# A change to a kernel

A Trainium2 kernel in raw Bass. Each change is traced through the code before it is run; then its result is given, and at the end why.

## The inputs

The reference program's inputs, by name, type and shape:

~~~text
x: float32 [4, 512, 128]
ctx_1024: float32 [4, 77, 128]
itok_BxS_0_1023: int32 [4, 512]
itok_BxS2_0_2047: int32 [4, 77]
mask_Bx1xSxS2_if1: int32 [4, 1, 512, 77]
L0_xattn_W_out: float32 [128, 128]
L0_xattn_b_out: float32 [128]
L0_ffn_W1: float32 [8, 128, 512]
L0_ffn_b1: float32 [8, 512]
L0_ffn_W2: float32 [8, 512, 128]
L0_ffn_b2: float32 [8, 128]
L0_ffn_Wr: float32 [128, 8]
L0_ffn_br: float32 [8]
L1_xattn_W_q: float32 [128, 128]
L1_xattn_b_q: float32 [128]
L1_xattn_W_k: float32 [128, 128]
L1_xattn_b_k: float32 [128]
L1_xattn_W_v: float32 [128, 128]
L1_xattn_b_v: float32 [128]
L1_ffn_router_w: float32 [128, 8]
L1_ffn_router_b: float32 [8]
L1_ffn_sw1: float32 [128, 256]
L1_ffn_sb1: float32 [256]
L1_ffn_sw2: float32 [256, 128]
L1_ffn_sb2: float32 [128]
L1_ffn_rw1: float32 [8, 128, 256]
L1_ffn_rb1: float32 [8, 256]
L1_ffn_rw2: float32 [8, 256, 128]
L1_ffn_rb2: float32 [8, 128]
L2_xattn_q1_w: float32 [128, 128]
L2_xattn_q2_w: float32 [128, 128]
L2_xattn_kv1_w: float32 [256, 128]
L2_xattn_kv2_w: float32 [256, 128]
L2_xattn_proj_w: float32 [128, 128]
L2_xattn_proj_b: float32 [128]
L2_xattn_norm_w: float32 [128]
L2_xattn_lambda_1: float32 [1, 16, 1, 1]
L2_xattn_lambda_2: float32 [1, 16, 1, 1]
L2_ffn_Wg: float32 [128, 8]
L2_ffn_bg: float32 [8]
L2_ffn_W1: float32 [8, 128, 512]
L2_ffn_b1: float32 [8, 512]
L2_ffn_W2: float32 [8, 512, 128]
L2_ffn_b2: float32 [8, 128]
L3_xattn_Wqkv: float32 [384, 128]
L3_xattn_Wout: float32 [128, 128]
L3_xattn_b_out: float32 [128]
L3_xattn_Wgate: float32 [128, 128]
L3_xattn_b_gate: float32 [128]
L3_xattn_gamma: float32 [128]
L3_xattn_beta: float32 [128]
L3_ffn_rms_weight: float32 [128]
L3_ffn_gate_w: float32 [8, 128]
L3_ffn_w1: float32 [8, 448, 128]
L3_ffn_w2: float32 [8, 128, 448]
L3_ffn_w3: float32 [8, 448, 128]
~~~

## The kernel

This version passes the check below. Parts that the changes do not touch are left out, as marked.

~~~python
from contextlib import ExitStack
import numpy as np
import concourse.bass as bass
from concourse import mybir
F32 = mybir.dt.float32
F32R = mybir.dt.float32r
I32 = mybir.dt.int32
ALU = mybir.AluOpType
ACT = mybir.ActivationFunctionType
AX = mybir.AxisListType
P = 128
B, S, K, D = 4, 512, 77, 128
NT = B * S // P
TG = S // P
NG = NT // TG
H, HD = 16, D // 16
RG, HR = 4, 4
E = 8
LN_EPS = 1e-5
# ... lines 20 to 22 left out
NBLK = -(-H * K // P)
BLOCKS = []
# ... lines 25 to 28 left out
VW = HD + 1
NHM = 3 * (NBLK - 1) + BLOCKS[-1][1]
VB = 12
VB_COLUMNS = [min(VB, NHM - i) for i in range(0, NHM, VB)]
# ... lines 33 to 57 left out
def build(nc, x_in, par_in, mask_in, w_in, out):
    ctx = ExitStack()
    def sb(name, shape, dt=F32):
        return ctx.enter_context(nc.sbuf_tensor(name, shape, dt))
    def under(name, widths, skip=()):
        with ExitStack() as freed:
            tensors = []
            for i, n in enumerate(widths):
                if i < len(skip) and skip[i]:
                    freed.enter_context(nc.sbuf_tensor(f"{name}_skip{i}", [P, skip[i]], F32))
                tensors.append(freed.enter_context(nc.sbuf_tensor(f"{name}{i}", [P, n], F32R)))
            return tensors
    def plain_sem(name):
        return ctx.enter_context(nc.semaphore(name))
    roles = {}
    class Signal:
        def __init__(self, role, total):
            sm, base = roles.get(role) or (ctx.enter_context(nc.semaphore(role)), 0)
            self.sem, self.base, self.total = sm, base, total
            roles[role] = (sm, base + total)
        def at(self, n):
            return self.base + n
    def sem(name, total=1):
        return Signal(name, total)
    with ctx:
        X = sb("X", [P, NT, D])
        xn = sb("xn", [P, NT, D])
        x_low = under("x_low", [NT * P])[0]
        xnT = sb("xnT", [P, NT * P])
        x_up = under("x_up", [NT * P])[0]
        qa = sb("qa", [P, NT * P])
        qb = sb("qb", [P, NT * P])
        par = sb("par", [P, NPAR])
        score = sb("score", [P, 3, H, K])
        hT = sb("hT", [P, 2, 4, 512])
        gact = score[:, 0, :, :].rearrange("p h k -> p (h k)")[:, 0:1024].rearrange("p (a n) -> p a n", a=2)
        w_halves_3, x_up_3 = under("gated", [8 * 4 * 112, NT * P], skip=[0, 4 * H * K - 8 * 4 * 112])
        regA = sb("regA", [P, 8192])
        w_halves = under("w_halves", [4 * 512], skip=[4096 + 4 * H * K])[0]
        regB = sb("regB", [P, 11264])
        kb_of = {f"L{i}x": reg[:, at:at + 4 * H * K].rearrange("p (s b h k) -> p s b h k", s=2, b=2, h=H)
                 for i, reg, at in ((0, regB, 4096), (2, regB, 4096), (3, regA, 0))}
        vaug = sb("vaug", [K, B, H + 1, VW])
        vblk = sb("vblk", [P, B, NHM * VW])
# ... lines 102 to 108 stand in the diff
        rstd = sb("rstd", [P, NT])
        vare = sb("vare", [P, NT])
        mhalf = sb("mhalf", [P, NT])
        mx = sb("mx", [P, 3, H])
        rec = sb("rec", [P, 2, H])
        lam = sb("lam", [P, H])
        oc = sb("oc", [P, 2, D])
        oc2 = sb("oc2", [P, 2, D])
        oss = sb("oss", [P, 2])
        osr = sb("osr", [P, 2])
        ocT = sb("ocT", [P, 2, P])
        attT = sb("attT", [P, 2, P])
        fin = sb("fin", [P, 5, D])
        gin = sb("gin", [P, 2, D])
        gdiff = sb("gdiff", [P, 2, D])
# ... lines 124 to 126 left out
        rs = sb("rs", [P, 6, 2 * NT])
        wts = sb("wts", [P, NT, 9])
        ctxn = score[0:K, 0, :, :].rearrange("p h k -> p (h k)")[:, 0:B * D].rearrange("p (b d) -> p b d", b=B)
        PS = ctx.enter_context(nc.psum_tensor("PS", [P, 8, 512], F32))
        def pc(name, rows=P):
            at, n = COLUMN[name]
            return par[0:rows, at:at + n]
        ident = pc("ident")
# ... lines 135 to 141 left out
        v_step = plain_sem("vector_step")
        p_step = plain_sem("pool_step")
# ... lines 144 to 148 left out
            def one(self):
                self.n += 1
                return 1
# ... lines 152 to 172 left out
        def sync_program(sp, last_x_done, x_dones):
# ... lines 174 to 191 left out
                        sp.dma_start(w3[:, e0:e1, :], w_in[f][2][:, e0:e1, :]).then_inc(w_loaded[f][i], 16)
                    sp.dma_start(w2[0:rows, e0:e1, :, :], w_in[f][1][:, e0:e1, :, :]).then_inc(w_loaded[f][i], 16)
            for g in range(NG):
# ... lines 195 to 249 stand in the diff
                for b in range(B):
                    nc.vector.bn_aggr(mv[0:K, b, :], stats[0:K, b, :]).then_inc(v_step, st.one())
                v.wait_ge(v_step, st.n)
                nc.vector.tensor_copy(rs[0:K, 0, 0:B], mv[0:K, 0:B, 1]).then_inc(s_var.sem, 1)
                v.wait_ge(s_rstd.sem, s_rstd.at(1))
                for b in range(B):
                    nc.vector.tensor_scalar(ctxn[:, b, :], pc("ctx", K)[:, b * D:b * D + D], mv[0:K, b, 0:1],
# ... lines 257 to 327 stand in the diff
            rstd_ready = sem("rstd", levels * NG)
            xn_ready = sem("xn", NT)
# ... lines 330 to 333 left out
            def vector(v, st):
                def statistics(level, g):
                    for t in range(TG * g, TG * g + TG):
                        if level == 0:
                            x_ready(v, t)
                            src = X[:, t, :]
                        else:
                            src = xn[:, t, :]
                        if level and second == "rms":
                            nc.vector.scalar_tensor_tensor(fin[:, t % 4, :], src, 1.0, src, ALU.mult, ALU.mult,
                                                                 accum_out=mv[:, t, 1:2]).then_inc(v_step, st.one())
                        else:
                            nc.vector.bn_stats(stats[:, t, :], src).then_inc(v_step, st.one())
                    v.wait_ge(v_step, st.n)
                    if level and second == "rms":
                        nc.vector.tensor_scalar(vare[:, TG * g:TG * g + TG], mv[:, TG * g:TG * g + TG, 1], 1.0 / D,
                                                RMS_EPS, ALU.mult, ALU.add).then_inc(var_ready.sem, 1)
# ... lines 351 to 356 left out
                def apply(level, g):
                    v.wait_ge(rstd_ready.sem, rstd_ready.at(NG * level + g + 1))
                    for t in range(TG * g, TG * g + TG):
                        src = X[:, t, :] if level == 0 else xn[:, t, :]
                        dst = xn[:, t, :] if level == 0 else qa[:, t * D:t * D + D]
# ... lines 362 to 383 left out
            def tensor(pe, route=None):
                for g in range(NG):
                    pe.wait_ge(xn_ready.sem, xn_ready.at(TG * (g + 1)))
                    if g >= 2:
                        read = upper_ready or xT_ready
                        pe.wait_ge(read.sem, read.at(g - 1))
                    for j in range(TG):
                        t = TG * g + j
                        src = xn[:, t, :] if levels == 1 else qa[:, t * D:t * D + D]
                        last = nc.tensor.transpose(PS[:, 4 + g % 2, j * P:j * P + P], src, ident)
                    last.then_inc(xT_psum.sem, 1)
                    if route and g:
                        route(pe, g - 1)
                if route:
                    route(pe, NG - 1)
# ... lines 399 to 415 left out
            def tensor(pe):
                for g in range(NG):
                    pe.wait_ge(xT_ready.sem, xT_ready.at(g + 1))
                    for s in range(n):
                        i = n * g + s
                        if i >= 2:
                            pe.wait_ge(q_used.sem, q_used.at(i - 1))
                        nc.tensor.matmul(PS[:, 6 + i % 2, :], pc(ws[s]), xnT[:, g * 512:g * 512 + 512],
                                         start=True, stop=True).then_inc(q_psum.sem, 1)
# ... lines 425 to 436 left out
            def vector(v, st):
                for g in range(NG):
                    c = slice(g * 512, g * 512 + 512)
                    v.wait_ge(q_psum.sem, q_psum.at(2 * g + 1))
                    nc.vector.tensor_tensor(qa[:, c], PS[:, 6, :], pc("cos"), ALU.mult).then_inc(q_used.sem, 1)
                    v.wait_ge(q_psum.sem, q_psum.at(2 * g + 2))
                    nc.vector.tensor_tensor(qb[:, c], PS[:, 7, :], pc("sin"), ALU.mult).then_inc(q_used.sem, 1)
                    v.wait_ge(q_used.sem, q_used.at(2 * g + 2))
                    nc.vector.tensor_tensor(qa[:, c], qa[:, c], qb[:, c], ALU.add).then_inc(q_ready.sem, 1)
            return dict(tensor=tensor, vector=vector, ready=q_ready, per=1, used=q_used, projections=n)
        def attention_stage(tag, q_ready, q_per, kv):
# ... lines 448 to 483 left out
            def tensor(pe):
                def scores(u):
# ... lines 486 to 491 left out
                    for r in range(RG):
                        last = nc.tensor.matmul(PS[:, r, 0:HR * K], q[s][:, t * P:t * P + P],
                                                kb[:, s, b % 2, HR * r:HR * r + HR, :], start=True, stop=True)
                    last.then_inc(scores_ready.sem, 1)
                def transposes(u):
                    pe.wait_ge(exp_ready.sem, exp_ready.at(u + 1))
                    for i, blocks in enumerate(groups):
# ... lines 499 to 501 left out
                        for j in blocks:
                            w = BLOCKS[j][2]
                            last = nc.tensor.transpose(PS[0:w, 4 + n % 2, (j % 4) * P:(j % 4) * P + P],
                                                       exps_of(u)[:, j * P:j * P + w], ident)
                        last.then_inc(pT_psum.sem, 1)
                def weighted(u):
# ... lines 508 to 510 left out
                    for j, (h0, nh, w) in enumerate(BLOCKS):
# ... lines 512 to 516 left out
                        else:
                            last = nc.tensor.matmul(PS[:, 6, h0 * VW:(h0 + nh) * VW], pT,
                                                    vblk[0:w, b, 3 * j * VW:(3 * j + nh) * VW],
                                                    start=False, stop=j == NBLK - 1)
                    last.then_inc(o_psum.sem, 1)
                def out_transpose(t):
                    pe.wait_ge(o_ready.sem, o_ready.at(t + 1))
                    if t:
                        free = g_in if tag == "L3x" else x_done
                        pe.wait_ge(free.sem, free.at(t))
                    nc.tensor.transpose(PS[:, 7, 0:P], (oc2 if tag == "L2x" else oc)[:, t % 2, :], ident)\
                        .then_inc(oT_psum.sem, 1)
                def out_project(t):
                    pe.wait_ge(oT_ready.sem, oT_ready.at(t + 1))
                    last = nc.tensor.matmul(PS[:, 7, P:2 * P], ocT[:, t % 2, :], pc(f"{tag}_wo"), start=True, stop=True)
                    if tag == "L3x":
                        last = nc.tensor.matmul(PS[:, 7, 2 * P:3 * P], pc("L3x_wo"), ocT[:, t % 2, :],
                                                start=True, stop=True)
                    last.then_inc(y_psum.sem, 1)
                def gate(t):
# ... lines 537 to 543 stand in the diff
                    if u + 2 < units:
                        scores(u + 2)
                    done = after_unit(u)
# ... lines 547 to 554 left out
                    if done is not None and tag == "L3x":
                        gate(done)
            def vector(v, st):
                def maxima(u):
# ... lines 559 to 561 left out
                    dst = score[:, u % 3, :, :]
                    dst4 = dst.rearrange("p (r h) k -> p r h k", r=RG)
                    m = mx[:, u % 3, :]
                    if tag == "L2x":
                        nc.vector.tensor_reduce(m, ps, AX.X, ALU.max).then_inc(v_step, st.one())
                        v.wait_ge(v_step, st.n)
                        nc.vector.tensor_tensor(dst4, ps, m.rearrange("p (r h) -> p r h", r=RG).unsqueeze(3)
                                                .to_broadcast([P, RG, HR, K]), ALU.subtract).then_inc(scores_used.sem, 1)
# ... lines 570 to 577 left out
                    nc.vector.tensor_reduce(m, dst, AX.X, ALU.max).then_inc(to_shift.sem, 1)
                def normalise(u):
# ... lines 580 to 585 left out
                    if tag == "L2x" and s:
                        nc.vector.tensor_tensor(r, r, lam[:, :], ALU.mult).then_inc(v_step, st.one())
# ... lines 588 to 667 left out
            def scalar(a, st):
                def exps(u):
                    ready = scores_used if sets == 2 else shifted
                    a.wait_ge(ready.sem, ready.at(u + 1))
# ... lines 672 to 674 left out
                for u in range(units + sets + (tag == "L3x")):
                    if tag == "L3x" and u >= 2:
                        t = u - 2
                        a.wait_ge(g_in.sem, g_in.at(t + 1))
                        nc.scalar.activation(gin[:, t % 2, :], gin[:, t % 2, :], ACT.Exp, scale=-1.0).then_inc(g_exp.sem, 1)
                    if u < units:
                        for i, blocks in enumerate(groups):
                            n, width = 3 * u + i, len(blocks) * P
# ... lines 683 to 685 left out
                            full = width if blocks[-1] < NBLK - 1 else width - P
                            nc.scalar.activation(hT[:, u % 2, i, 0:full], PS[:, 4 + n % 2, 0:full], ACT.Copy)\
                                .then_inc(*((pT_ready.sem, 1) if full == width else (a_step, st.one())))
                            if full < width:
                                rows = BLOCKS[-1][2]
                                nc.scalar.activation(hT[0:rows, u % 2, i, full:width], PS[0:rows, 4 + n % 2, full:width],
                                                     ACT.Copy).then_inc(pT_ready.sem, 1)
                    if u + 1 < units:
                        exps(u + 1)
            def pool(p, st):
                def spread_keys(b):
# ... lines 697 to 711 stand in the diff
                        if sets == 2 or t > 0:
                            spread_keys(t // TG + 1)
# ... lines 714 to 717 left out
                    if tag == "L2x":
                        p.wait_ge(ss_ready.sem, ss_ready.at(t + 1))
                        nc.gpsimd.tensor_scalar(oss[:, t % 2:t % 2 + 1], oss[:, t % 2:t % 2 + 1], 1.0 / D,
                                                RMS_EPS, ALU.mult, ALU.add).then_inc(p_step, st.one())
                        p.wait_ge(p_step, st.n)
                        nc.gpsimd.tensor_tensor(osr[:, t % 2:t % 2 + 1], oss[:, t % 2:t % 2 + 1], mhalf[:, 0:1],
                                                ALU.pow).then_inc(rms_ready.sem, 1)
            return dict(tensor=tensor, vector=vector, scalar=scalar, pool=pool, x_done=x_done)
        def single_stage(tag, q_ready, kv):
# ... lines 727 to 733 left out
            def tensor(pe):
                def scores(b):
                    pe.wait_ge(q_ready.sem, q_ready.at(b + 1))
                    if b >= 2:
                        pe.wait_ge(shifted.sem, shifted.at(b - 1))
                    for j in range(TG):
                        t = TG * b + j
# ... lines 741 to 746 stand in the diff
                        scores(b + 1)
                    pe.wait_ge(exp_ready.sem, exp_ready.at(b + 1))
                    for j in range(TG):
                        last = nc.tensor.transpose(PS[0:K, 2 + b % 2, j * P:j * P + P], score[:, b % 2, j, :], ident)
                    last.then_inc(pT_psum.sem, 1)
                    pe.wait_ge(pT_ready.sem, pT_ready.at(b + 1))
                    if b >= 2:
                        pe.wait_ge(x_done.sem, x_done.at(TG * (b - 1)))
                    for j in range(TG):
                        last = nc.tensor.matmul(PS[:, 4 + b % 2, j * P:j * P + P], hT[0:K, b % 2, 0, j * P:j * P + P],
                                                v1[:, b, :], start=True, stop=True)
                    last.then_inc(o_psum.sem, 1)
            def vector(v, st):
                def shift(b):
                    v.wait_ge(scores_ready.sem, scores_ready.at(b + 1))
                    ps = PS[:, b % 2, 0:TG * K].rearrange("p (j k) -> p j k", j=TG)
                    m = mx[:, b % 2, 0:TG]
                    nc.vector.tensor_reduce(m, ps, AX.X, ALU.max).then_inc(v_step, st.one())
                    v.wait_ge(v_step, st.n)
                    nc.vector.tensor_tensor(score[:, b % 2, 0:TG, :], ps, m.unsqueeze(2).to_broadcast([P, TG, K]),
                                            ALU.subtract).then_inc(shifted.sem, 1)
                shift(0)
                for b in range(B):
                    if b + 1 < B:
                        shift(b + 1)
                    v.wait_ge(exp_ready.sem, exp_ready.at(b + 1))
                    r = rec[:, b % 2, 0:TG]
                    nc.vector.tensor_reduce(r, score[:, b % 2, 0:TG, :], AX.X, ALU.add).then_inc(v_step, st.one())
                    v.wait_ge(v_step, st.n)
                    nc.vector.reciprocal(r, r).then_inc(v_step, st.one())
                    v.wait_ge(v_step, st.n)
                    v.wait_ge(o_psum.sem, o_psum.at(b + 1))
                    for j in range(TG):
                        t = TG * b + j
                        nc.vector.scalar_tensor_tensor(X[:, t, :], PS[:, 4 + b % 2, j * P:j * P + P], r[:, j:j + 1],
                                                       X[:, t, :], ALU.mult, ALU.add).then_inc(x_done.sem, 1)
            def scalar(a, st):
                def exps(b):
                    a.wait_ge(shifted.sem, shifted.at(b + 1))
                    nc.scalar.activation(score[:, b % 2, 0:TG, :], score[:, b % 2, 0:TG, :], ACT.Exp,
                                         scale=float(D) ** -0.5).then_inc(exp_ready.sem, 1)
# ... lines 788 to 794 left out
        def route_stage(tag, xT_ready):
# ... lines 796 to 807 left out
            def tensor(pe, g):
                pe.wait_ge(xT_ready.sem, xT_ready.at(g + 1))
                for t in range(TG * g, TG * g + TG):
                    last = nc.tensor.matmul(PS[:, 6, t * E:t * E + E], xnT[:, t * P:t * P + P], pc(f"{tag}_wr"),
                                            start=True, stop=True)
                    if t % TG == TG - 1:
                        last.then_inc(logits_psum.sem, 1)
# ... lines 815 to 819 left out
                        nc.tensor.matmul(PS[:, 7, i * P:i * P + P], pc("before"), oh, start=True, stop=True)
# ... lines 821 to 851 left out
            def vector(v, st, middle):
# ... lines 853 to 897 left out
                else:
# ... lines 899 to 928 left out
                    if tag == "L2f":
# ... lines 930 to 935 left out
                        side, step = 0, 1
                        while step < 2 * NT:
                            a, b = rc[:, side, :, :], rc[:, 1 - side, :, :]
                            nc.vector.tensor_copy(b[:, 0:step, :], a[:, 0:step, :]).then_inc(v_step, st.one())
                            nc.vector.tensor_tensor(b[:, step:, :], a[:, step:, :], a[:, 0:2 * NT - step, :], ALU.add).then_inc(v_step, st.one())
                            v.wait_ge(v_step, st.n)
                            side, step = 1 - side, 2 * step
# ... lines 943 to 946 left out
                        nc.vector.tensor_tensor(pos, work, oh12, ALU.mult).then_inc(v_step, st.one())
# ... lines 948 to 953 left out
                        nc.vector.tensor_tensor(work, oh12, both.unsqueeze(2).to_broadcast([P, 2 * NT, E]), ALU.mult).then_inc(v_step, st.one())
# ... lines 955 to 960 left out
                    if tag == "L1f":
                        nc.vector.memset(wts[:, :, E:E + 1], 1.0).then_inc(v_step, st.one())
                        nc.vector.tensor_tensor(wv, pr, eq, ALU.mult).then_inc(w_ready.sem, 1)
                    else:
                        nc.vector.tensor_tensor(w, pr, eq, ALU.mult).then_inc(v_step, st.one())
                        v.wait_ge(v_step, st.n)
                        nc.vector.tensor_tensor(wv, w, over_e(g12), ALU.mult).then_inc(w_ready.sem, 1)
# ... lines 968 to 974 left out
                        other = PS[:, 6 + g % 2, :].rearrange("p (t d) -> p t d", d=D)
                    nc.vector.tensor_tensor(xs, xs, other, ALU.add).then_inc(x_first.sem, 1)
# ... lines 977 to 983 stand in the diff
            w1, w3, w2 = views(tag)
            steps = n_e * NG
# ... lines 986 to 994 left out
            def tensor(pe):
                def hidden(n):
# ... lines 997 to 1003 left out
                    for k in range(chunks):
# ... lines 1005 to 1007 left out
                        for m in range(2 if gated else 1):
                            w_up, w_low = (halves[:, e % 2, m, u, k * rows:(k + 1) * rows] for u in range(2))
                            dst = PS[0:rows, 2 * m + i % banks, :]
                            nc.tensor.matmul(dst, w_up, upper[:, cols], start=True, stop=False)
                            nc.tensor.matmul(dst, w_up, x_low[:, cols], start=False, stop=False)
                            last = nc.tensor.matmul(dst, w_low, upper[:, cols], start=False, stop=True)
                        last.then_inc(h_psum.sem, 1)
                def output(n):
# ... lines 1016 to 1021 left out
                    for j in range(TG):
                        for k in range(chunks):
                            last = nc.tensor.matmul(PS[:, 4 + n % 2, j * P:j * P + P],
                                                    hT[0:rows, n % 2, k, j * P:j * P + P], w2[0:rows, e, k, :],
                                                    start=k == 0, stop=k == chunks - 1)
                    last.then_inc(y_psum.sem, 1)
                nm["tensor"](pe, ro["tensor"])
                hidden(0)
                ro["tensor_counts"](pe)
                for n in range(steps):
                    if n + 1 < steps:
                        hidden(n + 1)
# ... lines 1034 to 1039 stand in the diff
            def scalar(a, st):
                ro["scalar"](a, st)
                for i in range(steps * chunks):
# ... lines 1043 to 1048 stand in the diff
                            a.wait_ge(h_ready.sem, h_ready.at(i - 1))
                        nc.scalar.activation(gact[0:rows, i % 2, :], PS[0:rows, i % 2, :], c["act"]).then_inc(s_ready.sem, 1)
                    else:
# ... lines 1052 to 1054 left out
                        nc.scalar.activation(hT[:, n % 2, k, :], PS[:, i % 4, :], c["act"],
                                             bias=pc(f"{tag}_b1")[:, col:col + 1]).then_inc(h_ready.sem, 1)
            def vector(v, st):
                def gate(n):
                    for k in range(chunks):
                        i = n * chunks + k
                        v.wait_ge(s_ready.sem, s_ready.at(i + 1))
                        if k == 0 and n >= 2:
                            v.wait_ge(y_psum.sem, y_psum.at(n - 1))
                        nc.vector.tensor_tensor(hT[0:rows, n % 2, k, :], gact[0:rows, i % 2, :], PS[0:rows, 2 + i % 2, :],
                                                ALU.mult).then_inc(h_ready.sem, 1)
                ro["vector"](v, st, lambda: gate(0) if gated else None)
                v.wait_ge(ro["w_ready"].sem, ro["w_ready"].at(1))
                for n in range(steps):
                    e, g = n // NG, n % NG
                    if n == 2:
                        v.wait_ge(y_used.sem, y_used.at(2 * TG))
                        if not gated:
                            ro["vector_first"](v)
                        v.wait_ge(x_first.sem, x_first.at(NG))
                    if gated and n + 1 < steps:
                        gate(n + 1)
                    v.wait_ge(y_psum.sem, y_psum.at(n + 1))
                    for j in range(TG):
                        t = TG * g + j
                        if n >= NG:
                            v.wait_ge(y_used.sem, y_used.at(TG * (n - NG) + j + 1))
# ... lines 1082 to 1087 stand in the diff
                    p.wait_ge(h_psum.sem, h_psum.at(chunks * NG * (e - 1)))
                ws = [w1, w3] if gated else [w1]
                for m, w in enumerate(ws):
                    nc.gpsimd.tensor_copy(halves[:, e % 2, m, 0, :], w[:, e, :]).then_inc(p_step, st.one())
                p.wait_ge(p_step, st.n)
                for m, w in enumerate(ws):
                    ins = nc.gpsimd.tensor_tensor(halves[:, e % 2, m, 1, :], w[:, e, :],
                                                  halves[:, e % 2, m, 0, :].bitcast(F32), ALU.subtract)
                    ins.then_inc(*((w_split.sem, 1) if w is ws[-1] else (p_step, st.one())))
                p.wait_ge(p_step, st.n)
            def pool_early(p, st):
                split_weights(p, st, 0)
            def pool(p, st):
                for g in range(NG):
                    p.wait_ge(upper_ready.sem, upper_ready.at(g + 1))
                    p.wait_ge(logits_read.sem, logits_read.at(g + 1))
                    cols = slice(g * 512, g * 512 + 512)
                    nc.gpsimd.tensor_tensor(x_low[:, cols], xnT[:, cols], upper[:, cols].bitcast(F32), ALU.subtract)\
# ... lines 1106 to 1111 stand in the diff
            nc.vector.memset(vaug[:, :, :, HD:VW], 1.0).then_inc(v_step, st.one())
            nc.vector.memset(vaug[:, :, H:H + 1, 0:HD], 0.0).then_inc(v_step, st.one())
            nc.vector.memset(vfull[:, :, 3 * VW:], 0.0).then_inc(v_step, st.one())
            nc.vector.memset(mhalf[:, :], -0.5).then_inc(v_step, st.one())
            v.wait_ge(v_step, st.n)
            v.sem_inc(const_ready, 1)
            v.wait_ge(mask_loaded, 16)
            m = qb[:, 0:NT * K].bitcast(I32).rearrange("p (t k) -> p t k", t=NT)
            nc.vector.tensor_scalar(bound[:, :, :], m, 0, 3.0e38, ALU.not_equal, ALU.mult).then_inc(v_step, st.one())
# ... lines 1121 to 1125 left out
        stages.append(dict(vector=constants_vector, pool=constants_pool))
# ... lines 1127 to 1129 left out
        def tensor_start(pe):
            pe.wait_ge(par_in_1, 16)
        stages.append(dict(tensor=tensor_start))
        def after(sm, base=0):
# ... lines 1134 to 1136 left out
        def add(st):
            stages.append({k: st.get(k) for k in ("tensor", "vector", "scalar", "pool")})
            return st
        x_ready = loaded
# ... lines 1141 to 1159 stand in the diff
            x_ready = after(at["x_done"])
            tag = f"L{layer}f"
            if layer == 3:
# ... lines 1163 to 1169 stand in the diff
            x_ready = after(ff["x_done"], ff["base"])
        final = sem("x_final", NT)
        block = ctx.enter_context(nc.Block())
# ... lines 1173 to 1176 left out
        def _(pe):
            for s in stages:
                if s.get("tensor"):
                    s["tensor"](pe)
        @block.vector
        def _(v):
            st = Steps()
            for s in stages:
                if s.get("vector"):
                    s["vector"](v, st)
            for t in range(NT):
                x_ready(v, t)
                v.sem_inc(final.sem, 1)
# ... lines 1190 to 1202 left out
def bilinear(n_in, n_out):
    scale = n_out / n_in
    inv = 1.0 / scale
    kernel_scale = max(inv, 1.0)
    at = (np.arange(n_out, dtype=np.float64) + 0.5) * inv - 0.5
    x = np.abs(at[None, :] - np.arange(n_in, dtype=np.float64)[:, None]) / kernel_scale
    w = np.maximum(0.0, 1.0 - x)
    total = w.sum(axis=0, keepdims=True)
# ... lines 1211 to 1213 left out
def tables():
    pos = np.arange(128, dtype=np.float64)
    dist = np.abs(pos[None, :] - pos[:, None])
    bias = np.exp(-dist * 0.1) - dist * 0.05
# ... lines 1218 to 1223 left out
    cos = np.cos(ang)[:, d % half].T
    sin = np.sin(ang)[:, d % half].T * np.where(d < half, -1.0, 1.0)[:, None]
    heads = np.arange(P)[:, None] // HD == np.arange(H)[None, :]
    hmask = np.concatenate([(np.arange(P)[:, None] + j * P) // K == h0 + np.arange(min(3, NHM - 3 * j))[None, :]
                            for j, (h0, _, _) in enumerate(BLOCKS)], axis=1)
    wrap = np.arange(K + P)[None, :] % K == np.arange(K)[:, None]
    before = np.arange(P)[:, None] < np.arange(P)[None, :]
    return dict(ident=np.eye(P), heads=heads, headsc=heads * float(HD) ** -0.5, hmask=hmask, wrap=wrap, before=before, ones=np.ones((P, P)), cos=cos, sin=sin, tbias=tb,
                iota=np.tile(np.arange(E), (P, 1)))
# ... lines 1233 to 1244 left out
    ctx = a["ctx_1024"]
# ... lines 1246 to 1250 left out
        ctxT=ctx.transpose(2, 0, 1).reshape(D, B * K), ctx=ctx.transpose(1, 0, 2).reshape(K, B * D),
# ... lines 1252 to 1257 left out
        L2x_k2=kv2[:D].T, L2x_wo=a["L2_xattn_proj_w"].T, L2x_bo=row(a["L2_xattn_proj_b"]),
# ... lines 1259 to 1261 left out
        L3x_v=qkv[2 * D:].T, L3x_wo=a["L3_xattn_Wout"].T, L3x_bo=row(a["L3_xattn_b_out"]),
        L3x_boc=col(a["L3_xattn_b_out"]), L3x_wg=a["L3_xattn_Wgate"].T, L3x_bg=row(a["L3_xattn_b_gate"]),
        L3x_gamma=col(a["L3_xattn_gamma"]), L3x_beta=col(a["L3_xattn_beta"]),
# ... lines 1265 to 1267 left out
    for name, (at, n) in COLUMN.items():
# ... lines 1269 to 1288 left out
    for f, ws in w.items():
# ... lines 1290 to 1299 left out
~~~

## The check

Each version is built for the chip and then run in the instruction-level simulator with its race detector on. The run must end, and the outputs must be finite and agree with the reference within bounds. A version can fail by a data race, a semaphore race, a deadlock, NaN or inf, wrong values, a read of memory that it has not written, or a refusal by the build. The simulator fills memory that was never written with NaN and refuses most reads of bytes that still belong to an earlier tile. The race detector takes semaphore waits and drains, with what follows from them, as order. Queue order serves between TensorE's matmuls and transposes, except in the row-tile case below; on another engine it does not order a compute instruction's write after an earlier compute instruction's read, whatever the distance. It also counts as data races, when nothing orders them, two engines on one PSUM bank and 32-partition quadrant, reads included; two matmuls from different row tiles of one tiling mode into one bank and quadrant; and two Pool instructions in which different Q7 cores both read or both write the same 16 partitions, the cores being counted from each operand's start partition. A wait on an engine's compute instruction covers its earlier compute instructions. Most reads of SBUF or PSUM bytes last written under another tensor's name are refused, padding included.

## Change 1, to the kernel above

~~~diff
--- before.py
+++ after.py
@@ -102,7 +102,8 @@
         vfull = sb("vfull", [P, B, H * VW])
         k1T = sb("k1T", [P, B * K])
         k2T = sb("k2T", [P, B * K])
-        v1 = sb("v1", [K, B, D])
+        k3T = v1_space = sb("k3T", [P, B * D])
+        v1 = v1_space[0:K, :].rearrange("k (b d) -> k b d", b=B)
         bound = regB[:, 0:NT * K].rearrange("p (t k) -> p t k", t=NT)
         stats = sb("stats", [P, NT, 6])
         mv = sb("mv", [P, NT, 2])
@@ -195,55 +196,69 @@
                 sp.wait_ge(last_x_done.sem, last_x_done.at(TG * (g + 1)))
                 sp.dma_start(out[:, TG * g:TG * g + TG, :], X[:, TG * g:TG * g + TG, :]).then_inc(stored, 16)
             sp.wait_ge(stored, 16 * NG)
-        def kv_stages(tag):
+        def kv_stage(tag):
             multi = tag != "L1x"
-            psum_n = {"L0x": 0, "L1x": 2, "L2x": 3, "L3x": 4}[tag]
-            s_psum = sem("kv_psum", psum_n)
-            kT_ready = sem("kT_ready", 1)
-            v_ready = sem("v_ready", 1)
-            vb_psum = sem("vb_psum", len(VB_COLUMNS) if multi else 0)
-            vb_ready = sem("vb_ready", len(VB_COLUMNS) if multi else 0)
-            c_ready = sem("ctx_normalised", 1 if tag == "L3x" else 0)
-            cT_ready = sem("ctx_transposed", 1 if tag == "L3x" else 0)
-            s_var = sem("ctx_variance", 1 if tag == "L3x" else 0)
-            s_rstd = sem("ctx_rstd", 1 if tag == "L3x" else 0)
+            first_k, n_v, first_vb = {"L0x": (0, 0, 1), "L1x": (0, 1, 2), "L2x": (0, 2, 3), "L3x": (1, 3, 4)}[tag]
+            total = first_vb + (len(VB_COLUMNS) if multi else 0)
+            kv_psum = sem("kv_psum", total)
+            kv_read = sem("kv_read", total)
+            if tag == "L3x":
+                kT_ready = sem("keys_rotated")
+                c_ready = sem("ctx_normalised")
+                s_var = sem("ctx_variance")
+                s_rstd = sem("ctx_rstd")
             keysT = {"L0x": [pc("ctxT")], "L1x": [k1T[:, :]], "L2x": [k1T[:, :], k2T[:, :]], "L3x": [k2T[:, :]]}[tag]
-            def values(pe, bank, ctxT, w):
+            keysW = {"L0x": [], "L1x": ["L1x_wk"], "L2x": ["L2x_k1", "L2x_k2"], "L3x": ["L3x_k", "L3x_kr"]}[tag]
+            valuesW = {"L0x": None, "L1x": "L1x_wv", "L2x": "L2x_v1", "L3x": "L3x_v"}[tag]
+            ctxT = k1T[:, :] if tag == "L3x" else pc("ctxT")
+            def bank(i):
+                return (0 if tag == "L0x" else 6) + i % 2
+            def tensor_ctx(pe):
+                pe.wait_ge(c_ready.sem, c_ready.at(1))
                 for b in range(B):
-                    last = nc.tensor.matmul(PS[0:K, bank, b * D:b * D + D], ctxT[:, b * K:b * K + K], pc(w),
-                                            start=True, stop=True)
-                last.then_inc(s_psum.sem, 1)
-            def tensor_early(pe):
-                if tag == "L0x":
-                    return
+                    last = nc.tensor.transpose(PS[:, bank(0), b * K:b * K + K], ctxn[:, b, :], ident[0:K, 0:K])
+                last.then_inc(kv_psum.sem, 1)
+            def tensor_keys(pe):
                 if tag == "L1x":
                     pe.wait_ge(par_in_2, 16)
-                cT, ws = pc("ctxT"), {"L1x": ["L1x_wk"], "L2x": ["L2x_k1", "L2x_k2"], "L3x": ["L3x_k", "L3x_kr"]}[tag]
-                if tag == "L3x":
-                    pe.wait_ge(c_ready.sem, c_ready.at(1))
-                    for b in range(B):
-                        last = nc.tensor.transpose(PS[:, 3, b * K:b * K + K], ctxn[:, b, :], ident[0:K, 0:K])
-                    last.then_inc(s_psum.sem, 1)
-                    pe.wait_ge(cT_ready.sem, cT_ready.at(1))
-                    cT = k1T[:, :]
-                for i, w in enumerate(ws):
-                    nc.tensor.matmul(PS[:, i, 0:B * K], pc(w), cT, start=True, stop=True).then_inc(s_psum.sem, 1)
-                values(pe, 2, cT, {"L1x": "L1x_wv", "L2x": "L2x_v1", "L3x": "L3x_v"}[tag])
-            def scalar_early(a, st):
-                if tag == "L3x":
-                    a.wait_ge(s_psum.sem, s_psum.at(1))
-                    nc.scalar.activation(k1T[:, :], PS[:, 3, 0:B * K], ACT.Identity, scale=pc("L3x_gamma"),
-                                         bias=pc("L3x_beta")).then_inc(cT_ready.sem, 1)
-            def pool_early(p, st):
-                if tag == "L3x":
-                    p.wait_ge(s_var.sem, s_var.at(1))
-                    nc.gpsimd.tensor_scalar(rs[0:K, 2, 0:B], rs[0:K, 0, 0:B], LN_EPS, None, ALU.add).then_inc(p_step, st.one())
-                    p.wait_ge(p_step, st.n)
-                    nc.gpsimd.tensor_tensor(rs[0:K, 1, 0:B], rs[0:K, 2, 0:B], mhalf[0:K, 0:B], ALU.pow)\
-                        .then_inc(s_rstd.sem, 1)
-            def vector_early(v, st):
-                if tag != "L3x":
-                    return
+                if first_k:
+                    pe.wait_ge(kv_read.sem, kv_read.at(first_k))
+                for i, w in enumerate(keysW):
+                    nc.tensor.matmul(PS[:, bank(first_k + i), 0:B * K], pc(w), ctxT, start=True, stop=True)\
+                        .then_inc(kv_psum.sem, 1)
+            def tensor_values(pe):
+                if n_v >= 2:
+                    pe.wait_ge(kv_read.sem, kv_read.at(n_v - 1))
+                for b in range(B):
+                    last = nc.tensor.matmul(PS[0:K, bank(n_v), b * D:b * D + D], ctxT[:, b * K:b * K + K], pc(valuesW),
+                                            start=True, stop=True)
+                last.then_inc(kv_psum.sem, 1)
+            def tensor_blocks(pe, which):
+                pe.wait_ge(kv_read.sem, kv_read.at(n_v + 1))
+                for i in which:
+                    n = first_vb + i
+                    if n >= 2:
+                        pe.wait_ge(kv_read.sem, kv_read.at(n - 1))
+                    dst = PS[:, bank(n), 0:B * VB * VW].rearrange("p (b c) -> p b c", b=B)
+                    for j in range(4 * i, min(4 * i + 4, NBLK)):
+                        h0, at = BLOCKS[j][0], j * P % K
+                        w = min(3, NHM - 3 * j)
+                        last = nc.tensor.matmul(dst[:, :, 3 * (j % 4) * VW:(3 * (j % 4) + w) * VW],
+                                                pc("wrap", K)[:, at:at + P],
+                                                vaug[:, :, h0:h0 + w, :].rearrange("k b n w -> k b (n w)"),
+                                                start=True, stop=True)
+                    last.then_inc(kv_psum.sem, 1)
+            def scalar_ctx(a, st):
+                a.wait_ge(kv_psum.sem, kv_psum.at(1))
+                nc.scalar.activation(k1T[:, :], PS[:, bank(0), 0:B * K], ACT.Identity, scale=pc("L3x_gamma"),
+                                     bias=pc("L3x_beta")).then_inc(kv_read.sem, 1)
+            def pool_ctx(p, st):
+                p.wait_ge(s_var.sem, s_var.at(1))
+                nc.gpsimd.tensor_scalar(rs[0:K, 2, 0:B], rs[0:K, 0, 0:B], LN_EPS, None, ALU.add).then_inc(p_step, st.one())
+                p.wait_ge(p_step, st.n)
+                nc.gpsimd.tensor_tensor(rs[0:K, 1, 0:B], rs[0:K, 2, 0:B], mhalf[0:K, 0:B], ALU.pow)\
+                    .then_inc(s_rstd.sem, 1)
+            def vector_ctx(v, st):
                 for b in range(B):
                     nc.vector.bn_stats(stats[0:K, b, :], pc("ctx", K)[:, b * D:b * D + D]).then_inc(v_step, st.one())
                 v.wait_ge(v_step, st.n)
@@ -257,71 +272,75 @@
                                             rs[0:K, 1, b:b + 1], ALU.subtract, ALU.mult).then_inc(v_step, st.one())
                 v.wait_ge(v_step, st.n)
                 v.sem_inc(c_ready.sem, 1)
-            def vector(v, st):
-                if tag == "L1x":
-                    v.wait_ge(s_psum.sem, s_psum.at(1))
-                    nc.vector.tensor_scalar(k1T[:, :], PS[:, 0, 0:B * K], pc("L1x_bk"), None, ALU.add)\
-                        .then_inc(kT_ready.sem, 1)
-                    v.wait_ge(s_psum.sem, s_psum.at(2))
-                    nc.vector.tensor_tensor(v1[:, :, :], PS[0:K, 2, :].rearrange("k (b d) -> k b d", b=B),
-                                            pc("L1x_bv", K).unsqueeze(1).to_broadcast([K, B, D]), ALU.add)\
-                        .then_inc(v_ready.sem, 1)
-                    return
+            def vector_keys(v, st):
+                for i, w in enumerate(keysW):
+                    n = first_k + i
+                    src = PS[:, bank(n), 0:B * K]
+                    v.wait_ge(kv_psum.sem, kv_psum.at(n + 1))
+                    if tag == "L1x":
+                        nc.vector.tensor_scalar(k1T[:, :], src, pc("L1x_bk"), None, ALU.add).then_inc(kv_read.sem, 1)
+                    elif tag == "L2x":
+                        nc.vector.tensor_copy((k1T, k2T)[i][:, :], src).then_inc(kv_read.sem, 1)
+                    else:
+                        nc.vector.tensor_tensor((k2T, k3T)[i][:, 0:B * K].rearrange("p (b k) -> p b k", b=B),
+                                                src.rearrange("p (b k) -> p b k", b=B),
+                                                pc(("cos", "sin")[i])[:, 0:K].unsqueeze(1).to_broadcast([P, B, K]),
+                                                ALU.mult).then_inc(kv_read.sem, 1)
+                if tag == "L3x":
+                    v.wait_ge(kv_read.sem, kv_read.at(first_k + 2))
+                    nc.vector.tensor_tensor(k2T[:, :], k2T[:, :], k3T[:, 0:B * K], ALU.add).then_inc(kT_ready.sem, 1)
+            def vector_values(v, st):
                 if tag == "L0x":
                     v.wait_ge(par_in_1, 16)
-                    v.sem_inc(kT_ready.sem, 1)
-                if tag == "L2x":
-                    for i, dst in enumerate((k1T, k2T)):
-                        v.wait_ge(s_psum.sem, s_psum.at(i + 1))
-                        nc.vector.tensor_copy(dst[:, :], PS[:, i, 0:B * K]).then_inc(v_step, st.one())
-                    v.wait_ge(v_step, st.n)
-                    v.sem_inc(kT_ready.sem, 1)
-                if tag == "L3x":
-                    for i, (dst, tab) in enumerate(((k2T, "cos"), (k1T, "sin"))):
-                        v.wait_ge(s_psum.sem, s_psum.at(4))
-                        nc.vector.tensor_tensor(dst[:, :].rearrange("p (b k) -> p b k", b=B),
-                                                PS[:, i, 0:B * K].rearrange("p (b k) -> p b k", b=B),
-                                                pc(tab)[:, 0:K].unsqueeze(1).to_broadcast([P, B, K]), ALU.mult)\
-                            .then_inc(v_step, st.one())
-                    v.wait_ge(v_step, st.n)
-                    nc.vector.tensor_tensor(k2T[:, :], k2T[:, :], k1T[:, :], ALU.add).then_inc(kT_ready.sem, 1)
+                else:
+                    v.wait_ge(kv_psum.sem, kv_psum.at(n_v + 1))
+                if tag == "L1x":
+                    nc.vector.tensor_tensor(v1[:, :, :], PS[0:K, bank(n_v), :].rearrange("k (b d) -> k b d", b=B),
+                                            pc("L1x_bv", K).unsqueeze(1).to_broadcast([K, B, D]), ALU.add)\
+                        .then_inc(kv_read.sem, 1)
+                    return
                 for b in range(B):
-                    if tag == "L0x":
-                        src = pc("ctx", K)[:, b * D:b * D + D]
-                    else:
-                        v.wait_ge(s_psum.sem, s_psum.at(psum_n))
-                        src = PS[0:K, 2, b * D:b * D + D]
+                    src = (pc("ctx", K) if tag == "L0x" else PS[0:K, bank(n_v), :])[:, b * D:b * D + D]
                     nc.vector.tensor_copy(vaug[:, b, 0:H, 0:HD], src.rearrange("k (h d) -> k h d", h=H))\
                         .then_inc(v_step, st.one())
                 v.wait_ge(v_step, st.n)
-                v.sem_inc(v_ready.sem, 1)
-                for i, n in enumerate(VB_COLUMNS):
-                    v.wait_ge(vb_psum.sem, vb_psum.at(i + 1))
-                    by_block = PS[:, i, 0:B * VB * VW].rearrange("p (b n w) -> p b n w", b=B, w=VW)
-                    ms = pc("hmask")[:, VB * i:VB * i + n].unsqueeze(1).unsqueeze(3)
+                v.sem_inc(kv_read.sem, 1)
+            def vector_blocks(v, st, which):
+                for i in which:
+                    n, width = first_vb + i, VB_COLUMNS[i]
+                    v.wait_ge(kv_psum.sem, kv_psum.at(n if tag == "L0x" else n + 1))
+                    by_block = PS[:, bank(n), 0:B * VB * VW].rearrange("p (b n w) -> p b n w", b=B, w=VW)
+                    ms = pc("hmask")[:, VB * i:VB * i + width].unsqueeze(1).unsqueeze(3)
                     if i == 0:
                         nc.vector.tensor_tensor(vfull[:, :, 0:3 * VW].rearrange("p b (n w) -> p b n w", w=VW),
                                                 by_block[:, :, 0:3, :], ms[:, :, 0:3, :].to_broadcast([P, B, 3, VW]),
                                                 ALU.mult).then_inc(v_step, st.one())
-                    nc.vector.tensor_tensor(vblk[:, :, VB * i * VW:(VB * i + n) * VW].rearrange("p b (n w) -> p b n w", w=VW),
-                                            by_block[:, :, 0:n, :], ms.to_broadcast([P, B, n, VW]), ALU.mult)\
-                        .then_inc(vb_ready.sem, 1)
-                v.wait_ge(v_step, st.n)
-            def tensor(pe):
-                pe.wait_ge(v_ready.sem, v_ready.at(1))
-                if tag == "L1x":
-                    return
-                for j in range(NBLK):
-                    h0, at, i = BLOCKS[j][0], j * P % K, j // 4
-                    n = min(3, NHM - 3 * j)
-                    dst = PS[:, i, 0:B * VB * VW].rearrange("p (b c) -> p b c", b=B)
-                    last = nc.tensor.matmul(dst[:, :, 3 * (j % 4) * VW:(3 * (j % 4) + n) * VW],
-                                            pc("wrap", K)[:, at:at + P], vaug[:, :, h0:h0 + n, :].rearrange("k b n w -> k b (n w)"),
-                                            start=True, stop=True)
-                    if j % 4 == 3 or j == NBLK - 1:
-                        last.then_inc(vb_psum.sem, 1)
-            early = dict(tensor=tensor_early, vector=vector_early, scalar=scalar_early, pool=pool_early)
-            return early, dict(vector=vector, tensor=tensor), dict(keysT=keysT, kT_ready=kT_ready, vb_ready=vb_ready)
+                        v.wait_ge(v_step, st.n)
+                    dst = vblk[:, :, VB * i * VW:(VB * i + width) * VW].rearrange("p b (n w) -> p b n w", w=VW)
+                    nc.vector.tensor_tensor(dst, by_block[:, :, 0:width, :], ms.to_broadcast([P, B, width, VW]), ALU.mult)\
+                        .then_inc(kv_read.sem, 1)
+            parts = {}
+            def part(step, **engines):
+                for engine, f in engines.items():
+                    parts.setdefault(engine, {})[step] = f
+            if tag == "L3x":
+                part(6, vector=vector_ctx)
+                part(8, tensor=tensor_ctx)
+                part(10, scalar=scalar_ctx)
+            part(10, tensor=tensor_keys, vector=vector_keys)
+            part(12, tensor=tensor_values, vector=vector_values)
+            if multi:
+                part(14, tensor=lambda pe: tensor_blocks(pe, (0, 1)), vector=lambda v, st: vector_blocks(v, st, (0, 1)))
+                part(16, tensor=lambda pe: tensor_blocks(pe, (2,)), vector=lambda v, st: vector_blocks(v, st, (2,)))
+            def tensor_start(pe):
+                tensor_blocks(pe, (0, 1, 2))
+            def vector_start(v, st):
+                vector_values(v, st)
+                vector_blocks(v, st, (0, 1, 2))
+            keys_ready = {"L0x": (kv_read, 1), "L1x": (kv_read, 1), "L2x": (kv_read, 2)}.get(tag)
+            return dict(parts=parts, pool=pool_ctx if tag == "L3x" else None, tensor_start=tensor_start,
+                        vector_start=vector_start, keysT=keysT, kT_ready=keys_ready or (kT_ready, 1),
+                        all_read=(kv_read, total))
         def norm_stage(tag, x_ready, second=None, post=None):
             levels = 2 if second else 1
             var_ready = sem("var", levels * NG)
@@ -537,7 +556,8 @@
                     pe.wait_ge(aT_ready.sem, aT_ready.at(t + 1))
                     nc.tensor.matmul(PS[:, 7, 3 * P:4 * P], attT[:, t % 2, :], pc("L3x_wg"), start=True, stop=True)\
                         .then_inc(g_psum.sem, 1)
-                pe.wait_ge(kv["vb_ready"].sem, kv["vb_ready"].at(len(VB_COLUMNS)))
+                read, n_read = kv["all_read"]
+                pe.wait_ge(read.sem, read.at(n_read))
                 scores(0)
                 scores(1)
                 for u in range(units + sets):
@@ -697,15 +717,16 @@
                     for s in range(sets):
                         if b >= 2:
                             p.wait_ge(scores_ready.sem, scores_ready.at(sets * TG * (b - 1)))
-                        keys = kv["keysT"][s][:, b * K:b * K + K].unsqueeze(1).to_broadcast([P, H, K])
-                        nc.gpsimd.tensor_tensor(kb[:, s, b % 2, :, :], keys, spread.unsqueeze(2).to_broadcast([P, H, K]),
+                        keysT = kv["keysT"][s][:, b * K:b * K + K].unsqueeze(1).to_broadcast([P, H, K])
+                        nc.gpsimd.tensor_tensor(kb[:, s, b % 2, :, :], keysT, spread.unsqueeze(2).to_broadcast([P, H, K]),
                                                 ALU.mult).then_inc(kb_ready.sem, 1)
                 def shift(u):
                     p.wait_ge(to_shift.sem, to_shift.at(u + 1))
                     nc.gpsimd.tensor_tensor(score[:, u % 3, :, :], score[:, u % 3, :, :],
                                             mx[:, u % 3, :].unsqueeze(2).to_broadcast([P, H, K]), ALU.subtract)\
                         .then_inc(shifted.sem, 1)
-                p.wait_ge(kv["kT_ready"].sem, kv["kT_ready"].at(1))
+                keys, n_keys = kv["kT_ready"]
+                p.wait_ge(keys.sem, keys.at(n_keys))
                 spread_keys(0)
                 for t in range(NT):
                     if t % TG == 0 and t // TG + 1 < B:
@@ -741,6 +762,8 @@
                         last = nc.tensor.matmul(PS[:, b % 2, j * K:j * K + K], qa[:, t * P:t * P + P],
                                                 k1T[:, b * K:b * K + K], start=True, stop=True)
                     last.then_inc(scores_ready.sem, 1)
+                read, n_read = kv["all_read"]
+                pe.wait_ge(read.sem, read.at(n_read))
                 scores(0)
                 for b in range(B):
                     if b + 1 < B:
@@ -977,7 +1000,12 @@
             return dict(tensor=tensor, tensor_counts=tensor_counts, tensor_b2=tensor_b2, vector=vector,
                         vector_first=vector_first, scalar=scalar, scalar_b2=scalar_b2, w_ready=w_ready, x_first=x_first,
                         logits=logits_psum)
-        def ffn_stage(tag, nm, ro):
+        def ffn_stage(tag, nm, ro, kv=None):
+            kv_parts = kv["parts"] if kv else {}
+            def kv_part(engine, step, *args):
+                f = kv_parts.get(engine, {}).get(step)
+                if f:
+                    f(*args)
             upper_ready, logits_read, x_first = nm["upper_ready"], ro["logits"], ro["x_first"]
             c = FFNS[tag]
             n_e, chunks, rows, gated = c["experts"], c["chunks"], c["rows"], c["gated"]
@@ -1034,6 +1062,7 @@
                     output(n)
                     if n == 1:
                         ro["tensor_b2"](pe)
+                    kv_part("tensor", n, pe)
                 if tag in w_done:
                     pe.wait_ge(y_used.sem, y_used.at(TG * steps))
                     pe.sem_inc(w_done[tag], 1)
@@ -1043,6 +1072,8 @@
                     n, k = i // chunks, i % chunks
                     if n == 3 and k == 0:
                         ro["scalar_b2"](a, st)
+                    if k == 0:
+                        kv_part("scalar", n, a, st)
                     a.wait_ge(h_psum.sem, h_psum.at(i + 1))
                     if gated:
                         if i >= 2:
@@ -1082,6 +1113,7 @@
                         nc.vector.scalar_tensor_tensor(X[:, t, :], PS[:, 4 + n % 2, j * P:j * P + P],
                                                        wts[:, t, e:e + 1], X[:, t, :], ALU.mult, ALU.add)\
                             .then_inc(y_used.sem, 1)
+                    kv_part("vector", n, v, st)
             def split_weights(p, st, e):
                 p.wait_ge(w_loaded[tag][w_third(tag, e)], 48 if gated else 32)
                 if e >= 2:
@@ -1106,6 +1138,8 @@
                         .then_inc(x_split.sem, 1)
                 for e in range(1, n_e):
                     split_weights(p, st, e)
+                    if e == 3 and kv and kv["pool"]:
+                        kv["pool"](p, st)
             return dict(tensor=tensor, vector=vector, scalar=scalar, pool=pool, pool_early=pool_early, x_done=y_used, base=TG * NG * (n_e - 1))
         stages = []
         def constants_vector(v, st):
@@ -1141,19 +1175,15 @@
         x_dones = []
         for layer in range(4):
             tag = f"L{layer}x"
-            early, late, kv = kv_stages(tag)
-            add(early)
-            post = (pc("L3x_gamma"), pc("L3x_beta")) if layer == 3 else None
-            if layer == 3:
-                nm = add(norm_stage(tag, x_ready, "ln", post))
-            else:
+            if layer == 0:
+                kv = kv_stage(tag)
                 nm = add(norm_stage(tag, x_ready))
-            if layer == 0:
-                add(late)
+                add(dict(tensor=kv["tensor_start"], vector=kv["vector_start"]))
                 at = add(attention_stage(tag, nm["ready"], 1, kv))
             else:
+                nm = add(norm_stage(tag, x_ready, "ln" if layer == 3 else None,
+                                    (pc("L3x_gamma"), pc("L3x_beta")) if layer == 3 else None))
                 pj = add(proj_stage(tag, nm["ready"]))
-                add(late)
                 at = add(single_stage(tag, pj["ready"], kv) if layer == 1 else
                          attention_stage(tag, pj["ready"], pj["per"], kv))
             x_dones.append(at["x_done"])
@@ -1163,7 +1193,8 @@
                 nm = norm_stage(tag, x_ready, "rms", (pc("L3f_rms"), 0.0))
             else:
                 nm = norm_stage(tag, x_ready)
-            ff = ffn_stage(tag, nm, route_stage(tag, nm["ready"]))
+            kv = kv_stage(f"L{layer + 1}x") if layer < 3 else None
+            ff = ffn_stage(tag, nm, route_stage(tag, nm["ready"]), kv)
             add(dict(pool=ff["pool_early"]))
             add({k: nm[k] for k in ("vector", "scalar", "pool")})
             add(ff)
~~~

### Trace

1. The hunks, in diff order.
   - `v1` becomes a view of a new tensor `k3T`, `[P, B * D]`, rows 0 to 76.
   - `kv_stages` becomes `kv_stage`. Six signals fold into `kv_psum` and `kv_read`, with banks `(0 if tag == "L0x" else 6) + i % 2`, and parts numbered 6 to 16.
   - Vector code splits into keys, values and blocks. L3x uses `k3T` as its sine scratch.
   - The attention and single stages wait on `kv["all_read"]`.
   - Pool waits on the pair in `kv["kT_ready"]`.
   - `ffn_stage` takes `kv` and calls `kv_part` on tensor, scalar and vector at step n. Pool runs `pool_ctx` at e == 3.
   - The layer loop builds L0x's kv alone, and builds layer+1's kv inside each FFN but the last.

2. Space and names. The old `v1` had 77 partitions of 4·128 fp32, 2048 bytes. `k3T` is 512 fp32, also 2048 bytes, and allocation reserves the bytes on every partition. Growth is nil. L1x writes `v1[:, :, :]` under the tensor k3T, and `hT` × `v1` reads it under the same tensor. L3x writes `k3T[:, 0:B*K]`, columns 0 to 307, before adding them. Each read has a writer under that name.

3. Block counts, needed for the semaphores. H·K = 16·77 = 1232, so NBLK = ceil(1232/128) = 10. The last block starts at row 1152 and holds rows of heads 14 and 15, so its head count should be 2, giving NHM = 3·9 + 2 = 29 (lines 25 to 28, which fill BLOCKS, are left out). `VB_COLUMNS` is then [12, 12, 5], length 3. That agrees with the constant `(0, 1, 2)` in `tensor_start`, which also covers blocks 0-3, 4-7 and 8-9.

4. L0x, tensor side. The tuple is `first_k, n_v, first_vb = 0, 0, 1`, so `total` = 1 + 3 = 4. The loop layer 0 adds `tensor_start`, which runs `tensor_blocks(pe, (0, 1, 2))`.
   - It waits `kv_read.at(1)`.
   - i=0: n=1, bank 1, one increment of `kv_psum` (1).
   - i=1: n=2, bank 0, waits `kv_read.at(1)`, increments (2).
   - i=2: n=3, bank 1, waits `kv_read.at(2)`, increments (3).

   `tensor_keys` and `tensor_values` are not called for L0x, because layer 0 adds only the two start functions.

5. L0x, vector side. `vector_values` waits `par_in_1`, copies into `vaug`, then `v.sem_inc(kv_read.sem, 1)`, giving `kv_read` = 1. Blocks wait `kv_psum.at(n if tag == "L0x" else n + 1)`, that is 1, 2, 3, and each increments `kv_read`: 2, 3, 4. Bank 1 is rewritten at n=3 only after `kv_read` reaches 2, the read of block 0. Attention's wait for `all_read`, `at(4)`, is met exactly, and pool's `kv_read.at(1)` is met too. L0x itself runs. The special case `n if tag == "L0x"` shows that `kv_psum` gets 3 increments here, not 4.

6. Does the declared total match those 3 increments? `kv_psum = sem("kv_psum", total)` passes 4. In `Signal`, `roles[role] = (sm, base + total)` stores 4 as the next base, and `at(n)` returns `self.base + n`. Nothing in the printed code increments `kv_psum` a fourth time: the only sites are `tensor_ctx`, `tensor_keys`, `tensor_values` and `tensor_blocks`. The passing version declared `sem("kv_psum", psum_n)` with 0 for L0x, and `vb_psum` separately with 3, so its totals matched the increments. For L1x, therefore, base = 4 while the semaphore's value is 3.

7. L1x, inside L0f. The parts are 10 (keys) and 12 (values).
   - Tensor step 10: `keysW` has one entry, bank 6; `first_k` is 0, so no wait on `kv_read`. `kv_psum` goes 3 → 4.
   - Vector step 10: `v.wait_ge(kv_psum.sem, kv_psum.at(n + 1))` with n=0 is a wait for 5.
   - Tensor step 12: `n_v` = 1, so no `kv_read` wait; bank 7 is written, `kv_psum` 4 → 5. If tensor reaches this while vector waits, the key read goes on, late but with the right data.
   - Vector step 12: waits `kv_psum.at(n_v + 1)` = 4 + 2 = 6.

8. Can anything bring `kv_psum` to 6? The next increment is the L2x key matmul, which is step 10 of L1f on the tensor queue. To get there tensor must finish L0f and L1x. The L1x single stage waits `pe.wait_ge(read.sem, read.at(n_read))`, with `kv_read` base 4 and total 2, a wait for 6. `kv_read` stands at 4 after L0x and would be 5 after the L1x keys; the sixth comes only from `vector_values` of L1x, the instruction behind the unmet wait. The cycle is closed: vector waits for 6 in `kv_psum`, tensor waits for 6 in `kv_read`. The remaining FFN accumulations and the L1x norm also sit behind the stuck vector queue.

9. Do unseen lines alter this? If L0f were gated, vector would already stop at step 10, as `gate(12)` would be issued behind the wait for 5. If it had too few steps to reach part 12, `kv_read` would still not reach 6 and tensor could not pass `all_read`. Every variant stops.

10. Remaining places, briefly. Bank 6 and 7 reuse at step 10: routing and `x_first` use both banks, and vector waits `x_first.at(NG)` at n == 2. Lines 1016 to 1021, `output`'s waits, are left out, so the link from there to tensor cannot be quoted. L2x rewrites `k1T`, whose matmul readers precede the `y_psum` increments of L1f on the tensor queue. L3x `kv_read` gets its first increment from scalar, but `tensor_keys` waits for it before the matmuls that vector's later increments follow. None of these precedes the stop in L0f.

11. Forecast. The fault met first and on every schedule is the off-by-one base of `kv_psum`: L0x reserves 4 and increments 3, so vector's wait for 6 in L1x is never met and tensor then stays blocked too. No race or bad read was found before it. The run is expected to hang.

Verdict before the run: it deadlocks (chance of passing: 3 in 100).

### Result

The version deadlocked.

~~~text
DeadlockException: Deadlock detected!
simulate(): machine quiescent with 8 timeline(s) still parked — deadlock:
  Core 0: DVE waits for PE, PE waits for DVE.
  Core 0: DVE is stuck at I-8116 (TensorTensor, kernel.py:298): kv_psum (Sem126) is 5 and must be >= 6. PE I-2355 (Matmult, kernel.py:227) would add 1, but comes 793 instructions after I-1411, where PE is stuck; 12 more instructions would add to it.
  Core 0: PE is stuck at I-1411 (EventSemaphore, just before kernel.py:1052): y_used (Sem161) is 52 and must be >= 56. DVE I-8119 (TensorScalarPtr, kernel.py:1113) would add 1, but comes 2 instructions after I-8116, where DVE is stuck; 475 more instructions would add to it.
  Core 0: ACT is stuck at I-11646 (EventSemaphore, just before kernel.py:1086): h_psum (Sem157) is 68 and must be >= 69. PE I-1431 (Matmult, kernel.py:1041) would add 1, but comes 19 instructions after I-1411, where PE is stuck; 387 more instructions would add to it.
  Core 0: SP is stuck at I-73 (DMACopy, kernel.py:191): L0f_experts_done (Sem119) is 0 and must be >= 1. PE I-1964 (EventSemaphore, just before kernel.py:412) would add 1, but comes 472 instructions after I-1411, where PE is stuck.
  Core 0: PL is stuck at I-13364 (TensorCopy, kernel.py:1123): h_psum (Sem157) is 68 and must be >= 80. PE I-1431 (Matmult, kernel.py:1041) would add 1, but comes 19 instructions after I-1411, where PE is stuck; 387 more instructions would add to it.
~~~

## Trying a fix

Steps 6 to 8 found this fault. DVE I-8116 wants `kv_psum` at 6 and sees 5: base 4 plus 2, although L0x raised it only three times. PE then waits for `y_used` 56 against 52, earlier than step 8's `all_read` wait. L0x must reserve 3 in `kv_psum`.

~~~diff
--- before.py
+++ after.py
@@ -201,5 +201,5 @@
             first_k, n_v, first_vb = {"L0x": (0, 0, 1), "L1x": (0, 1, 2), "L2x": (0, 2, 3), "L3x": (1, 3, 4)}[tag]
             total = first_vb + (len(VB_COLUMNS) if multi else 0)
-            kv_psum = sem("kv_psum", total)
+            kv_psum = sem("kv_psum", total - (tag == "L0x"))
             kv_read = sem("kv_read", total)
             if tag == "L3x":
~~~

L0x then reserves 3, so the L1x base equals the count. The other stages add 2, 6 and 7, as declared, and `kv_read` adds 4, 2, 6 and 7. The patch takes no space and moves no instruction. The risk is what the stop hid: reuse of banks 6 and 7, `k1T`, `rs` and `ctxn` inside the later FFNs, parts of which are left out. The printed waits appear to order them. Chance of passing: 82 in 100.

The patched version passed the check.

The pass confirms that the base was the whole fault the check could find: `kv_psum` now reserves 3 for L0x, and the kernel, with the stages inside all three FFNs that carry them, ran to the end with outputs within the bounds, though the patched version was not run on a chip. The patch cures the fault. It adds no wait and gives up no overlap and no part of the change. The totals of `kv_psum` and `kv_read` in the other stages match their printed increments. The order of the reuse of banks 6 and 7 rests partly on left-out lines, such as the waits of `output`, so for that only the pass speaks.

## Why change 1 failed

The rule that decides the case comes from the code: `Signal` turns each declared total into the base of the next stage with that role, so a role's total must equal its increments wherever a later stage takes its base from it. Before the change, `kv_psum` left the block matmuls to a separate `vb_psum`, so a stage without projections simply declared 0.

A chip would hang as well, since the Trainium skill's page "Debugging Trainium Hangs" lists unsatisfiable semaphore waits as a cause.

The trace in hindsight. Step 6 decided it, and the counts in step 7 hold.

Step 8 is false in "tensor waits for 6 in `kv_read`": PE never reached that wait, being stuck earlier, inside L0f, on `y_used`. The cycle closes through the FFN accumulations that the same step mentions behind the vector queue.

The first run settles that DVE passed the key read's wait, so the gated case of step 9 did not arise. Step 3's block counts, resting on left-out BLOCKS lines, fit the runs. Step 10 is false in "None of these precedes the stop in L0f": the L1x key and value matmuls wrote banks 6 and 7 inside L0f before DVE stopped, since `kv_psum` had reached 5. Only that step's L2x and L3x places lay beyond the hang. The patched version ran through all of them and passed, without testing any of them alone.

To carry over. When stages share a semaphore through a running base, count each stage's actual increments against the total it declares, above all for a stage that skips one of the steps the total counts.
